# Edge counts by one block matmul per quad, and aggregation opened by a quad-wide one-hot instead of a zero matmul

A Trainium2 kernel in raw Bass, reviewed for correctness before it was run.

## The reference

~~~python
import numpy as np
import jax
import jax.numpy as jnp
def _softmax(x, axis=-1):
    return jax.nn.softmax(x, axis=axis)
def _gelu(x):
    return jax.nn.gelu(x, approximate=True)
def _silu(x):
    return jax.nn.silu(x)
def _sigmoid(x):
    return jax.nn.sigmoid(x)
def _layernorm(x, axis=-1, eps=1e-05):
    m = jnp.mean(x, axis=axis, keepdims=True)
    v = jnp.var(x, axis=axis, keepdims=True)
    return (x - m) / jnp.sqrt(v + eps)
def _scatter_add(tgt, idx, src, axis=0):
    return tgt.at[idx].add(src)
def _segment_sum(src, seg, n):
    return jax.ops.segment_sum(src, seg, n)
kernel_name = 'mk_gnn_resnorm_d1_gnn_r8_82d4e1'
def setup_inputs(seed: int=0):
    np.random.seed(seed)
    _w = jnp.asarray
    def _rec_inputs():
        import jax
        import jax.numpy as jnp
        _gk = jax.random.key(seed)
        x = -0.000202 + 1 * jax.random.normal(jax.random.fold_in(_gk, 1), (12500, 128), jnp.float32)
        src = jax.random.randint(jax.random.fold_in(_gk, 2), (200000,), 0, 12500, jnp.int32)
        dst = jax.random.randint(jax.random.fold_in(_gk, 3), (200000,), 0, 12500, jnp.int32)
        _o = jnp.argsort(dst, stable=True)
        src = src[_o]
        dst = dst[_o]
        edge_attr_42 = 0.000171677 + 1.0001 * jax.random.normal(jax.random.fold_in(_gk, 11), (200000, 42), jnp.float32)
        edge_weight = jax.random.uniform(jax.random.fold_in(_gk, 13), (200000,), jnp.float32, 0.0, 0.999998)
        node_vec = jax.random.uniform(jax.random.fold_in(_gk, 14), (12500,), jnp.float32, 0.0, 0.999994)
        return (x, src, dst, edge_attr_42, edge_weight, node_vec)
    x, src, dst, edge_attr_42, edge_weight, node_vec = _rec_inputs()
    def _L0_gnn_setup():
        import jax, jax.numpy as jnp
        import numpy as np
        NODE_EMB_DIM = 16
        NUM_REL = 10
        def _rgcn_layer(x, src, dst, edge_type, w_rel, root, bias):
            N = x.shape[0]
            seg = dst * NUM_REL + edge_type
            xs = x[src]
            sums = jax.ops.segment_sum(xs, seg, num_segments=N * NUM_REL)
            cnt = jax.ops.segment_sum(jnp.ones(seg.shape, x.dtype), seg, num_segments=N * NUM_REL)
            mean = (sums / jnp.maximum(cnt, 1.0)[:, None]).reshape(N, NUM_REL, -1)
            return jnp.einsum('nrd,rdo->no', mean, w_rel) + x @ root + bias
        key = jax.random.key(seed)
        ks = jax.random.split(key, 10)
        N, E, C = (6250, 100000, 128)
        s = 1.0 / np.sqrt(C).astype(np.float32)
        x = jax.random.normal(ks[0], (N, C), jnp.float32)
        last_update = jax.random.uniform(ks[1], (N,), jnp.float32)
        t = jax.random.uniform(ks[2], (E,), jnp.float32)
        msg = jax.random.normal(ks[3], (E, 2 * NODE_EMB_DIM + NUM_REL), jnp.float32)
        w_rel1 = jax.random.normal(ks[4], (NUM_REL, C, C), jnp.float32) * s
        root1 = jax.random.normal(ks[5], (C, C), jnp.float32) * s
        b1 = jnp.zeros((C,), jnp.float32)
        w_rel2 = jax.random.normal(ks[6], (NUM_REL, C, C), jnp.float32) * s
        root2 = jax.random.normal(ks[7], (C, C), jnp.float32) * s
        b2 = jnp.zeros((C,), jnp.float32)
        edge_index = jax.random.randint(ks[8], (2, E), 0, N, dtype=jnp.int32)
        return dict(x=x, last_update=last_update, t=t, msg=msg, w_rel1=w_rel1, root1=root1, b1=b1, w_rel2=w_rel2, root2=root2, b2=b2, edge_index=edge_index)
    _L0_gnn_all = _L0_gnn_setup()
    _L0_gnn_in = {k: v for k, v in _L0_gnn_all.items() if k in ('w_rel1', 'root1', 'b1', 'w_rel2', 'root2', 'b2')}
    del _L0_gnn_all
    return {'x': x, 'src': src, 'dst': dst, 'edge_attr_42': edge_attr_42, 'edge_weight': edge_weight, 'node_vec': node_vec, 'L0_gnn_w_rel1': _L0_gnn_in['w_rel1'], 'L0_gnn_root1': _L0_gnn_in['root1'], 'L0_gnn_b1': _L0_gnn_in['b1'], 'L0_gnn_w_rel2': _L0_gnn_in['w_rel2'], 'L0_gnn_root2': _L0_gnn_in['root2'], 'L0_gnn_b2': _L0_gnn_in['b2']}
def reference(x, src, dst, edge_attr_42, edge_weight, node_vec, L0_gnn_w_rel1, L0_gnn_root1, L0_gnn_b1, L0_gnn_w_rel2, L0_gnn_root2, L0_gnn_b2):
    import jax
    import jax.numpy as jnp
    def _L0_gnn_ref(x, last_update, t, msg, w_rel1, root1, b1, w_rel2, root2, b2, edge_index):
        import jax, jax.numpy as jnp
        import numpy as np
        NODE_EMB_DIM = 16
        NUM_REL = 10
        def _rgcn_layer(x, src, dst, edge_type, w_rel, root, bias):
            N = x.shape[0]
            seg = dst * NUM_REL + edge_type
            xs = x[src]
            sums = jax.ops.segment_sum(xs, seg, num_segments=N * NUM_REL)
            cnt = jax.ops.segment_sum(jnp.ones(seg.shape, x.dtype), seg, num_segments=N * NUM_REL)
            mean = (sums / jnp.maximum(cnt, 1.0)[:, None]).reshape(N, NUM_REL, -1)
            return jnp.einsum('nrd,rdo->no', mean, w_rel) + x @ root + bias
        src, dst = (edge_index[0], edge_index[1])
        edge_type = jnp.argmax(msg[:, NODE_EMB_DIM:-NODE_EMB_DIM], axis=1).astype(jnp.int32)
        h = jax.nn.relu(_rgcn_layer(x, src, dst, edge_type, w_rel1, root1, b1))
        return _rgcn_layer(h, src, dst, edge_type, w_rel2, root2, b2)
    edge_index = jnp.stack([src, dst])
    x = _layernorm(x + _L0_gnn_ref(x, node_vec, edge_weight, edge_attr_42, L0_gnn_w_rel1, L0_gnn_root1, L0_gnn_b1, L0_gnn_w_rel2, L0_gnn_root2, L0_gnn_b2, edge_index), axis=-1)
    return x
_drawn_inputs = setup_inputs
def setup_inputs(seed=0):
    import zlib
    import numpy as np
    out = dict(_drawn_inputs(seed))
    spreads = {'L0_gnn_b1': (0.0, 0.1), 'L0_gnn_b2': (0.0, 0.386)}
    factors = {}
    for name, (base, spread) in spreads.items():
        noise = np.random.default_rng([zlib.crc32(name.encode()), seed]).standard_normal(out[name].shape)
        drawn = base * np.exp(spread * noise) if base else spread * noise
        out[name] = jnp.asarray(drawn.astype(out[name].dtype))
    for name, factor in factors.items():
        out[name] = (out[name] * factor).astype(out[name].dtype)
    return out
~~~

## The kernel before

This version passed the check below.

Parts that the change does not touch are left out, as marked.

~~~python
import concourse.bass as bass
from concourse import mybir
from contextlib import ExitStack
F32 = mybir.dt.float32
BF16 = mybir.dt.bfloat16
I32 = mybir.dt.int32
U32 = mybir.dt.uint32
ALU = mybir.AluOpType
ACT = mybir.ActivationFunctionType
AX = mybir.AxisListType
N = 12500
E = 200000
C = 128
R = 10
MSG = 42
TYPE0 = 16
P = 128
GT = 8
GE = GT * P
NGROUP = -(-E // GE)
GPAD = 2 * 4
NG = NGROUP + GPAD
W = 96
U = 4
TURNS = NGROUP // U
FARW = 512
NFAR = -(-N // FARW)
NCOL = NFAR * FARW
SPARE = N + 100
NBLOCK = -(-N // P)
NPAIR = NBLOCK // 2
LASTN = N - (NBLOCK - 1) * P
RC = R * C
YCHUNK = [(0, 512), (512, 512), (1024, 256)]
AHEAD = 3
LAG = 2
PADDST = 1.0e6
HALF = [(0, P), (P, NGROUP - P)]
LASTE = E - (NGROUP - 1) * GE
LASTP = LASTE // GT
TE = U * GE
XR = 4
XTURNS = (NBLOCK - XR) // XR
EPS = 1e-5
assert TURNS * U == NGROUP and NPAIR * 2 == NBLOCK and LASTP * GT == LASTE
def general_path(nc, ctx, branch_sems, x, src, dst, edge_attr, w_rel1, root1, b1, w_rel2, root2, b2, out, table1, table2,
# ... lines 47 to 49 left out
    with mem:
        def sb(name, shape, dt=F32):
            return mem.enter_context(nc.sbuf_tensor("g_" + name, shape, dt))
        def sem(name):
            shared = next(free, None)
            return ctx.enter_context(nc.semaphore("g_" + name)) if shared is None else shared
# ... lines 56 to 107 left out
        S = room[:, 0:2 * GT * W].rearrange("p (q j w) -> p q j w", q=2, j=GT)
# ... lines 109 to 113 left out
        ps_look = mem.enter_context(nc.psum_tensor("g_ps_look", [P, 2, 512], F32))
        ps_agg = mem.enter_context(nc.psum_tensor("g_ps_agg", [P, 512], F32))
        ps_cnt = mem.enter_context(nc.psum_tensor("g_ps_cnt", [P, 512], F32))
        ps_y = [mem.enter_context(nc.psum_tensor(f"g_ps_y{k}", [P, 512], F32)) for k in range(3)]
        ps_root = mem.enter_context(nc.psum_tensor("g_ps_root", [P, 512], F32))
# ... lines 119 to 182 left out
        NCONST = 10
        def tiles(tab, g, n=1):
            return tab[:, bass.ds(g * GT, n * GT)]
        def load_attr(eng, i, last=False, done=None):
            done = attr_in if done is None else done
            full = U - 1 if last else U
# ... lines 189 to 206 left out
        SPANS = [(0, LAG, False), (LAG, TURNS, True)]
        def general_pool(pool):
            g_ = nc.gpsimd
            g_.memset(ident[:], 0.0).then_inc(consts_done, 1)
            pool.wait_ge(consts_done, 1)
            g_.affine_select(out=ident[:], in_=ident[:], compare_op=ALU.not_equal, fill=1.0, base=0,
# ... lines 213 to 275 left out
        def general_sp(sp):
# ... lines 277 to 304 left out
            def load_types(g, q, freed):
                if freed is not None:
                    sp.wait_ge(look_ready, freed)
                sp.dma_start(typ_oh[:, q, :], type_row[bass.ds(g, 1), :].to_broadcast([R, GE])
                             ).then_inc(typ_in[q], 16)
            def serve_turn(i, types=U, save=True, attr=True, last=False):
                for s in range(types):
                    if s == 2:
# ... lines 313 to 363 left out
        def general_act(act):
            a_ = nc.scalar
            def take_xt(b, q, n, used):
# ... lines 367 to 369 left out
                a_.copy(h_s[:, q, 0:n], ps_xt[q][:, 0:n]).then_inc(xt_done, 1)
            def take_block(l, u, q, n, first=False):
                b = u * 2 + q
                bt = b + l * NBLOCK
# ... lines 374 to 407 left out
            def next_indices(l, i, s):
# ... lines 409 to 411 left out
                give_indices(i * U + (U + s), s)
            def relu(u, last=False):
                n = P + LASTN if last else 2 * P
                a_.activation(h_s[:, :, :].rearrange("p q n -> p (q n)")[:, 0:n], acc[:, bass.ds(u * (2 * P), n)],
                              ACT.Relu).then_inc(relu_done, 1)
            def pair(u, last=False):
                relu(u, last)
                for q in range(2):
# ... lines 420 to 439 left out
            pair(NPAIR - 1, last=True)
            def copy_pair(u, last=False):
                n = P + LASTN if last else 2 * P
                act.wait_ge(fin_ready, u + 1)
# ... lines 444 to 472 left out
        def general_pe(pe):
            t_ = nc.tensor
            def turn_x(w, r, n=P, first=False):
                w, r = w + r // XR, r % XR
                q = r % 2
                pe.wait_ge(x_loaded[r], w * 16 + 16)
                if not first:
                    pe.wait_ge(xt_done, w * XR + (r - 1))
                t_.transpose(ps_xt[q][:, 0:n], x_in[0:n, r, :], ident[0:n, 0:n]).then_inc(xt_ready, 1)
            def make_block(l, u, q, n, mid=None):
                b = u * 2 + q
# ... lines 484 to 512 left out
            far = pe.value_load(flag_i[0:1, 1:2], min_val=0, max_val=1)
            def count(slot):
                for j in range(GT):
                    last = t_.matmul(counts, lhsT=hit_typ[:, slot, j, :], rhs=hit[:, slot, j, :],
                                     start=(j == 0), stop=(j == GT - 1))
                return last
            with pe.If(stream < 1):
                with pe.Fori(0, NGROUP) as g:
                    pe.wait_ge(pre_hit, g + 1)
                    count(0).then_inc(pre_ready, 1)
                with pe.If(far > 0):
                    pe.wait_ge(y_taken, 3 * NBLOCK + 3)
# ... lines 525 to 529 left out
            def make_counts(g, s):
                pe.wait_ge(hit_ready, g + 1)
                pe.wait_ge(cnt_done, g + 1)
                count(s).then_inc(cnt_ready, 1)
            def look_up(g, s):
                base = pe.value_load(row_base[0:1, bass.ds(g, 1)], min_val=0, max_val=N - 1)
# ... lines 536 to 547 left out
            def aggregate(l, i, s):
                pe.wait_ge(S_ready, i * U + (l * NGROUP + s + 1))
                pe.wait_ge(rows_in[s], i * (16 * GT) + (16 * GT * (l * TURNS + 1)))
                pe.wait_ge(agg_done, i * U + (l * NGROUP + s + 1))
# ... lines 552 to 593 left out
            for u in (NPAIR - 2, NPAIR - 1):
                pe.wait_ge(relu_done, u + 1)
                for q in range(2):
                    make_block(1, u, q, LASTN if (u == NPAIR - 1 and q) else P)
            def turn_pair(u, last=False):
                pe.wait_ge(fin_z, u + 1)
                pe.wait_ge(fin_copied, u + 1)
# ... lines 601 to 619 left out
        def general_dve(dve):
# ... lines 621 to 653 left out
            NT = NGROUP * GT
# ... lines 655 to 665 left out
            G_ = NGROUP
# ... lines 667 to 688 left out
            far = dve.value_load(flag_i[0:1, 1:2], min_val=0, max_val=1)
            def bc(ap, n, w):
                return ap.rearrange("p (n u) -> p n u", u=1).to_broadcast([P, n, w])
            def bc1(ap, n, w):
                return ap.rearrange("p (u w) -> p u w", u=1).to_broadcast([P, n, w])
            def make_hit(slot, g):
# ... lines 695 to 699 left out
            def count_window(row, g):
                return cnt[0:R, bass.ds(dve.value_load(row[0:1, bass.ds(g, 1)], min_val=0, max_val=SPARE), W)]
            def make_types(turn, chain, before, used, again=False):
                cols = bass.ds(turn * (U * GT), U * GT)
                def step(n, ins):
# ... lines 705 to 713 left out
                if not again:
                    v_.scalar_tensor_tensor(out=idx_t[:, cols], in0=idx_t[:, cols], scalar=float(R),
                                            in1=typ_t[:, cols], op0=ALU.mult, op1=ALU.add).then_inc(typed, 1)
                    dve.wait_ge(typed, turn + 1)
                dve.sem_inc(held, 1)
            def far_windows(t):
                return v_.tensor_scalar(far_d[:, :], far0[:, :], -1.0, far_t[:, bass.ds(t, 1)], ALU.mult, ALU.add)
            with dve.If(stream < 1):
# ... lines 722 to 726 left out
                with dve.Fori(0, NGROUP) as g:
# ... lines 728 to 731 left out
                    dve.wait_ge(pre_ready, g + 1)
                    v_.tensor_tensor(win, counts, win, ALU.add).then_inc(pre_done, 1)
                with dve.If(far > 0):
                    with dve.Fori(0, NT) as t:
# ... lines 736 to 739 left out
                        with dve.Fori(0, NFAR) as k:
                            dve.wait_ge(far_v[0], t * (NFAR + 1) + k + 2)
                            v_.tensor_scalar(far_hitb, iota_far[:, :], far_d[:, bass.ds(k, 1)], None,
                                             ALU.is_equal).then_inc(far_a[0], 1)
                            dve.wait_ge(far_b[0], t * NFAR + k + 1)
                            win = cnt[0:R, bass.ds(k * FARW, FARW)]
                            v_.tensor_tensor(win, ps_y[0][0:R, :], win, ALU.add).then_inc(far_v[0], 1)
            for i in range(2):
                dve.wait_ge(first_attr, i * 16 + 16)
                make_types(i, own_loop[0], i * 5, attr_used)
            for g in range(U):
                make_hit(g, g)
                make_hit_typ(g, g).then_inc(hit_ready, 1)
            def add_counts(g):
                win = count_window(row_count, g)
                dve.wait_ge(cnt_ready, g + 1)
                dve.wait_ge(cnt_done, g + 1)
                v_.tensor_tensor(win, counts, win, ALU.add).then_inc(cnt_done, 1)
            for g in range(AHEAD):
                add_counts(g)
# ... lines 760 to 766 left out
            def add_sums(l, i, s):
# ... lines 768 to 771 left out
                win = acc[:, bass.ds(base, W)]
                v_.tensor_tensor(win, sums, win, ALU.add).then_inc(agg_done, 1)
            type_onehot(0, 16)
            type_onehot(1, 16)
            dve.wait_ge(root_done, NBLOCK + 1)
            with dve.Fori(0, TURNS) as i:
                for s in range(U):
# ... lines 779 to 788 left out
                    link_in(2, i, 3 * U, 3 * s + 2, v_.reciprocal(tiles(c_t, g), cnt_e[:, :]))
                    make_S(i, s).then_inc(S_ready, 1)
                    if s < U - 2:
                        type_onehot(s % 2, i * 32 + (16 * (s // 2) + 32))
# ... lines 793 to 795 left out
                    if s:
                        add_sums(0, i, s - 1)
                    dve.wait_ge(S_ready, g + 1)
                    make_hit(s, g + U)
                    make_hit_typ(s, g + U).then_inc(hit_ready, 1)
# ... lines 801 to 812 left out
            def far_sums(l):
                v = far_v[2 + l]
                dve.wait_ge(idx_ready, (l + 1) * (NGROUP + U))
                with dve.Fori(0, NT) as t:
# ... lines 817 to 819 left out
                    with dve.Fori(0, NFAR) as k:
                        dve.wait_ge(v, t * (NFAR + 1) + k + 2)
                        v_.tensor_scalar(far_hit, iota_far[:, :], far_d[:, bass.ds(k, 1)],
                                         c_t[:, bass.ds(t, 1)], ALU.is_equal, ALU.mult).then_inc(far_a[2 + l], 1)
                        dve.wait_ge(far_b[2 + l], t * NFAR + k + 1)
                        win = acc[:, bass.ds(k * FARW, FARW)]
                        v_.tensor_tensor(win, ps_y[0][:, :], win, ALU.add).then_inc(v, 1)
                dve.wait_ge(v, NT * (NFAR + 1) + 1)
            FARSTEPS = 1 + GT * (NFAR + 5)
# ... lines 829 to 861 left out
            dve.wait_ge(root_done, 2 * NBLOCK + 1)
            def residual(u, last=False):
                dve.wait_ge(fin_out, u + 1)
                dve.wait_ge(fin_ready, u + 2)
# ... lines 866 to 870 left out
                else:
                    v_.tensor_tensor(z, ps_fin, x_in[:, 0:2, :], ALU.add).then_inc(own_loop[4], 1)
                dve.wait_ge(own_loop[4], u + 1)
                for q in range(2):
# ... lines 875 to 887 left out
            for start, end, behind in SPANS:
                with dve.Fori(start, end) as i:
                    for s in range(U):
                        g = i * U + s
                        dve.wait_ge(S_ready, g + (NGROUP - U + 1))
                        link_in(7, i, U, s, make_hit(s, g))
                        make_S(i, s).then_inc(S_ready, 1)
                        if s >= 1:
                            add_sums(1, i, s - 1)
# ... lines 897 to 916 left out
TILES = -(-E // P)
PER = 7
LAPS = NBLOCK // PER
OCTS = 2 * NBLOCK
QUADS = 2 * OCTS
TPAD = 8 * OCTS
CHUNKS = -(-TILES // P)
TWIN = 14
TCOL = TWIN * R
QWIN = 51
QCOL = QWIN * R
RN = PER * P
RING = RN + QWIN
FULLT = E // P
HALFT = E - FULLT * P
NATF = (CHUNKS - 1) * P
OFFMAX = QWIN - TWIN
TOPMAX = RN - QWIN - 3 * P
AROW = GT * MSG
assert LAPS * PER == NBLOCK and TPAD >= TILES and QUADS * 4 == TPAD and TOPMAX > P
PE_ = mybir.EngineType.PE
DVE_ = mybir.EngineType.DVE
IN_RANGE = "the flag that chooses this path is computed from the same rows and bounds them"
def gnn_kernel(nc, x, src, dst, edge_attr, w_rel1, root1, b1, w_rel2, root2, b2, out, table1, table2,
               type_row, row_scratch):
    ctx = ExitStack()
    with ctx:
        def sb(name, shape, dt=F32):
            return ctx.enter_context(nc.sbuf_tensor(name, shape, dt))
        def ps(name):
            return ctx.enter_context(nc.psum_tensor(name, [P, 512], F32))
        def sem(name):
            return ctx.enter_context(nc.semaphore(name))
# ... lines 950 to 1001 left out
        NCONST = 10
# ... lines 1003 to 1036 left out
        flag_i = sb("flag_i", [1, 1], I32)
        sorted_p = sb("sorted_p", [P, 1])
        attr = sb("attr", [P, PER, 2 * GT, MSG])
        amax = sb("amax", [P, 2 * GT])
        ahit = sb("ahit", [P, 2 * GT, R])
        typ_p = sb("typ_p", [P, 2 * GT])
        typ_a = sb("typ_a", [P, 2, P], BF16)
        idx_s = sb("idx_s", [P, PER, GT], U32)
        rows = sb("rows", [P, PER, GT, C])
        S = sb("S", [P, 2, GT, TCOL])
        hit = sb("hit", [P, 2, GT, TWIN], BF16)
        hit_typ = sb("hit_typ", [P, 2, GT * R + P], BF16)
        ring = sb("ring", [P, R, RING])
        cnt_ring = sb("cnt_ring", [R, RING])
        rc_s = sb("rc_s", [P, R])
        rc_all = sb("rc_all", [P, NBLOCK * R])
        wall = [sb(f"wall{l}", [P, R, C]) for l in range(2)]
        root = [sb(f"root{l}", [P, C]) for l in range(2)]
        x_in = sb("x_in", [P, PER, C])
        xt_s = sb("xt_s", [P, P])
        prod = sb("prod", [P, R + 4, C])
        z_s = sb("z_s", [P, C])
        h_s = sb("h_s", [P, C])
# ... lines 1060 to 1064 left out
        PLANES = [(0, R + 2), (1, R + 4)]
# ... lines 1066 to 1081 left out
        def rows_there(l, i, o, last):
            short = GT - tiles_of(2 * PER - 1, True)
            gone = (l if o % PER == PER - 1 else 0) * short + GT - tiles_of(o, last)
            return i * (2 * GT * 16) + ((l * LAPS * 2 + o // PER + 1) * GT - gone) * 16
        def bc(ap, n, w):
            return ap.rearrange("p (n u) -> p n u", u=1).to_broadcast([P, n, w])
        def bc1(ap, n, w):
            return ap.rearrange("p (u w) -> p u w", u=1).to_broadcast([P, n, w])
        def block_rows(b):
# ... lines 1091 to 1093 left out
        def _(pool):
            g_ = nc.gpsimd
            g_.memset(ident[:], 0.0).then_inc(consts_done, 1)
            pool.wait_ge(consts_done, 1)
            g_.affine_select(out=ident[:], in_=ident[:], compare_op=ALU.not_equal, fill=1.0, base=0,
# ... lines 1099 to 1104 left out
            g_.memset(eps[:], EPS).then_inc(consts_done, 1)
            g_.memset(zero_b[:], 0.0).then_inc(consts_done, 1)
            g_.memset(hit_typ[:], 0.0).then_inc(consts_done, 1)
            def gather(l, slot, j, at):
                pool.indirect_dma_start(
                    out=rows[:, slot, j, :], out_offset=None, in_=(x, htab)[l][:, :],
                    in_offset=bass.IndirectOffsetOnAxis(ap=at, axis=0)).then_inc(rows_in[slot], 16)
            pool.wait_ge(idx_done, 1)
            for o in range(PER):
# ... lines 1114 to 1136 left out
        def _(sp):
            def load_natural(ap, nat, done):
# ... lines 1139 to 1143 left out
                sp.dma_start(tile[FULLT - NATF:FULLT - NATF + 1, CHUNKS - 1, 0:HALFT],
                             ap[FULLT * P:E].rearrange("(p c) -> p c", p=1)).then_inc(done, 16)
            def load_attr(s, k, last=False):
                tile = attr[:, k, :, :].rearrange("p (s j) m -> p s (j m)", j=GT)
                if last:
# ... lines 1149 to 1222 left out
        def _(act):
# ... lines 1224 to 1246 left out
            with act.If(fast > 0):
# ... lines 1248 to 1260 left out
                def take_xt(l, b):
                    act.wait_ge(xt_ready, b + (l * NBLOCK + 1))
                    if not (l == 0 and isinstance(b, int) and b == 0):
                        act.wait_ge(y_ready, b * 3 + l * NBLOCK * 3)
                    a_.copy(xt_s[:, :], ps_misc[:, P:2 * P]).then_inc(xt_taken, 1)
                def relu(b):
                    act.wait_ge(red_done, b + 1)
# ... lines 1268 to 1270 left out
                def root_of_variance(b):
                    act.wait_ge(fin_z, b + 1)
                    a_.activation(std[:, :], mv[:, 1:2], ACT.Sqrt, bias=eps[:, 0:1]).then_inc(fin_std, 1)
                def take_block(l, b, at):
                    bb = b + l * NBLOCK
                    act.wait_ge(rc_done, bb + 1)
# ... lines 1277 to 1287 left out
                    a_.copy(ring[:, :, at * P:(at + 1) * P], zero_f[:, 0:1].rearrange("p (a u) -> p a u", a=1)
                            .to_broadcast([P, R, P])).then_inc(ring_zeroed, 1)
                for l in range(2):
                    for i, first, last in laps(act):
# ... lines 1292 to 1315 left out
        def _(pe):
# ... lines 1317 to 1327 left out
            pe.wait_ge(turn_taken, 8)
            t_.transpose(ps_misc[0:1, P:2 * P], sorted_p[:, 0:1], ident[:, :]).then_inc(row_turned, 1)
            pe.wait_ge(flags_done, 1)
            fast = pe.value_load(flag_i[0:1, 0:1], min_val=0, max_val=1)
# ... lines 1332 to 1334 left out
            with pe.If(fast > 0):
                def turn_types(s):
                    pe.wait_ge(typ_ready, s + 1)
                    for h in range(2):
                        ins = t_.matmul(ps_misc[:, h * GT:(h + 1) * GT], lhsT=typ_a[:, h, :], rhs=pick[:, :],
                                        start=True, stop=True)
                    ins.then_inc(typ_turned, 1)
                def offsets(g):
                    _, off = nc.values_load_multi_w_load_instructions(
                        off_i[0:1, bass.ds(g * GT, GT)], engines=(PE_,), min_val=0, max_val=OFFMAX,
                        skip_runtime_bounds_check_because=IN_RANGE)
                    return off
                def count(g, sl, off):
                    pe.wait_ge(hit_ready, g + 1)
                    pe.wait_ge(cnt_taken, g + 1)
                    for h in range(2):
                        t_.matmul(ps_cnt[:, h * 64:h * 64 + QWIN], lhsT=zero_b[:, 0:P], rhs=zero_b[:, 0:QWIN],
                                  start=True, stop=False)
                        for c in range(4):
                            j = 4 * h + c
                            ins = t_.matmul(ps_cnt[:, bass.ds(off[j] + h * 64, TWIN)],
                                            lhsT=hit_typ[:, sl, j * R:j * R + P], rhs=hit[:, sl, j, :],
                                            start=False, stop=(c == 3))
                    ins.then_inc(cnt_ready, 1)
                def aggregate(l, i, o, off, last):
                    g = i * (2 * PER) + (l * OCTS + o)
                    pe.wait_ge(S_ready, g + 1)
                    pe.wait_ge(rows_in[o % PER], rows_there(l, i, o, last))
                    for h in range(2):
                        pe.wait_ge(agg_taken, g * 2 + (h + 1))
                        t_.matmul(ps_agg[h][:, 0:QCOL], lhsT=zero_b[:, 0:P], rhs=zero_b[:, 0:QCOL],
                                  start=True, stop=False)
                        for c in range(4):
                            j = 4 * h + c
                            ins = t_.matmul(ps_agg[h][:, bass.ds(off[j] * R, TCOL)], lhsT=rows[:, o % PER, j, :],
                                            rhs=S[:, o % 2, j, :], start=False, stop=(c == 3))
                        ins.then_inc(agg_ready, 1)
                def turn_x(l, b, k, types=None):
                    pe.wait_ge(x_loaded[k], (b - k) // PER * 16 + (l * LAPS + 1) * 16 if isinstance(b, int) else
                               l * LAPS * 16 + types[1] * 16 + 16)
                    pe.wait_ge(xt_taken, b + (l * NBLOCK + 1))
                    if l == 0 and types[0] is not None:
                        pe.wait_ge(typ_taken, types[0])
                    t_.transpose(ps_misc[:, P:2 * P], x_in[:, k, :], ident[:, :]).then_inc(xt_ready, 1)
                def turn_counts(b, k, octs):
                    pe.wait_ge(xt_taken, b + 2)
                    pe.wait_ge(cnt_taken, octs + 1)
                    pe.sem_inc(held, 1)
                    t_.transpose(ps_misc[:, 300:300 + R], cnt_ring[:, k * P:(k + 1) * P], ident[0:R, 0:R]
                                 ).then_inc(rc_turned, 1)
                def transform(l, b, k, quads):
                    bb = b + l * NBLOCK
                    pe.wait_ge(agg_taken, quads + (l * QUADS + 2))
                    for q in range(3):
                        pe.wait_ge(y_taken, bb * 3 + (q + 1))
                        for c in range(min(4, R - 4 * q)):
                            r = 4 * q + c
                            ins = t_.matmul(ps_y[q][:, c * C:(c + 1) * C], lhsT=ring[:, r, k * P:(k + 1) * P],
                                            rhs=wall[l][:, r, :], start=True, stop=True)
                        if q == 2:
# ... lines 1395 to 1398 left out
                for l in range(2):
# ... lines 1400 to 1404 left out
                    for i, first, last in laps(pe):
                        for k in range(PER):
# ... lines 1407 to 1411 left out
                                else:
                                    pe.wait_ge(rc_done, s - 1)
                                turn_types(s + 1)
                            elif l == 0:
                                pe.wait_ge(rc_done, s - 1)
                            for h in range(2):
                                o = 2 * k + h
                                off = offsets(i * (2 * PER) + o)
                                if l == 0:
                                    count(i * (2 * PER) + o, o % 2, off)
                                aggregate(l, i, o, off, last)
                                if h == 0 and not (first and k == 0):
                                    turn_x(l, s - 1, (k - 1) % PER,
                                           (s + 2 if more else s + 1, i if k > 0 else i - 1))
                            if not (first and k == 0):
                                if k == 1 and not first:
                                    pe.wait_ge(fold_done, i + l * (LAPS - 1))
                                if l == 0:
                                    turn_counts(s - 1, (k - 1) % PER, s * 2 + 1)
# ... lines 1431 to 1438 left out
        def _(dve):
            v_ = nc.vector
            steps = [0]
            def link(ins):
                steps[0] += 1
                ins.then_inc(own, 1)
                dve.wait_ge(own, steps[0])
            v_.memset(nat_s[:, CHUNKS - 1, :].bitcast(I32), 0).then_inc(pad_set, 1)
            v_.memset(nat_d[:, CHUNKS - 1, :].bitcast(I32), int(PADDST)).then_inc(pad_set, 1)
            v_.memset(first_t[:, :].bitcast(I32), N).then_inc(pad_set, 1)
            v_.memset(last_t[:, :].bitcast(I32), N).then_inc(pad_set, 1)
# ... lines 1450 to 1453 left out
            for q, bank in enumerate(tp_bank):
                n = min(4 * P, TPAD - 4 * P * q)
                dve.wait_ge(turned, q + 1)
                ins = v_.tensor_copy(idx_t[:, 4 * P * q:4 * P * q + n], bank[:, 0:n])
                ins.then_inc(turn_taken, 1)
            dve.wait_ge(turn_taken, 4)
            dve.sem_inc(idx_done, 1)
            dve.wait_ge(dst_in, 48)
            link(v_.tensor_copy(nat_d[:, :, :], nat_d[:, :, :].bitcast(I32)))
            v_.tensor_tensor(nat_r[:, :, :], nat_d[:, :, :], nat_d[:, :, 0:1].to_broadcast([P, CHUNKS, P]),
                             ALU.subtract).then_inc(nat_ready, 1)
            rising = S[:, :, :, :].rearrange("p a j c -> p (a j c)")[:, 0:CHUNKS * (P - 1)]
            rising = rising.rearrange("p (k c) -> p k c", k=CHUNKS)
            link(v_.tensor_tensor(rising, nat_d[:, :, 1:P], nat_d[:, :, 0:P - 1], ALU.is_ge))
            link(v_.tensor_reduce(out=sorted_p[:, 0:1], in_=S[:, :, :, :].rearrange("p a j c -> p (a j c)")
                                  [:, 0:CHUNKS * (P - 1)], op=ALU.min, axis=AX.X))
            dve.sem_inc(nat_ready, 1)
            for q, bank in enumerate(tp_bank):
                n = min(4 * P, TPAD - 4 * P * q)
                dve.wait_ge(turned, 4 + q + 1)
                v_.tensor_copy(rel_t[:, 4 * P * q:4 * P * q + n], bank[:, 0:n]).then_inc(turn_taken, 1)
            dve.wait_ge(turn_taken, 8)
            link(v_.memset(rel_t[:, TILES:TPAD], PADDST))
            T = TILES
# ... lines 1478 to 1510 left out
            dve.wait_ge(row_turned, 1)
            link(v_.tensor_reduce(out=flag[:, 5:6], in_=ps_misc[0:1, P:2 * P], op=ALU.min, axis=AX.X))
            link(v_.tensor_reduce(out=flag[:, 7:8], in_=flag[:, 0:6], op=ALU.min, axis=AX.X))
            link(v_.tensor_copy(flag_i[:, 0:1], flag[:, 7:8]))
            dve.sem_inc(flags_done, 1)
            link(v_.tensor_scalar(p16[:, 8:16], p16[:, 0:8], 0.0, None, ALU.is_ge))
            link(v_.scalar_tensor_tensor(out=p16[:, 8:16], in0=p16[:, 0:8], scalar=16.0, in1=p16[:, 8:16],
                                         op0=ALU.is_lt, op1=ALU.mult))
            link(v_.tensor_copy(pick[:, :], p16[:, 8:16]))
            link(v_.tensor_tensor(p16[:, 8:16], p16[:, 8:16], p16[:, 0:8], ALU.mult))
            link(v_.tensor_reduce(out=pm[:, 0:1], in_=p16[:, 8:16], op=ALU.add, axis=AX.X))
            link(v_.tensor_scalar(spread[:, :, :], bc(iota_c[:, 0:16], 16, GT), pm[:, 0:1], -1.0, ALU.is_equal,
                                  ALU.mult))
            link(v_.tensor_copy(ps_iota[:, 0:TCOL], iota_c[:, :]))
            fast = dve.value_load(flag_i[0:1, 0:1], min_val=0, max_val=1)
            with dve.If(fast < 1):
                for done, full in ((weights_in[0], 32), (weights_in[1], 32), (bias_in, 32), (ring_clear, 1),
                                   *((s, 16) for s in attr_in + x_loaded), *((s, 16 * GT) for s in rows_in)):
                    dve.wait_ge(done, full)
                dve.sem_inc(clean, 1)
                general_dve(dve)
            with dve.If(fast > 0):
                dve.sem_inc(agg_taken, 2)
# ... lines 1534 to 1537 left out
                def make_types(s, use, k, full):
# ... lines 1539 to 1541 left out
                    dve.wait_ge(typ_step, s * 3 + 1)
                    v_.tensor_tensor(ahit[:, :, :], a, bc(amax[:, :], 2 * GT, R), ALU.is_equal).then_inc(attr_used, 1)
                    dve.wait_ge(attr_used, s + 1)
                    v_.tensor_tensor(ahit[:, :, :], ahit[:, :, :], bc1(rev_r[:, :], 2 * GT, R), ALU.mult
# ... lines 1546 to 1556 left out
                def take_types(s):
                    cols = bass.ds(s * (2 * GT), 2 * GT)
                    dve.wait_ge(typ_turned, s + 1)
                    v_.tensor_copy(typ_t[:, cols], ps_misc[:, 0:2 * GT])
                    v_.scalar_tensor_tensor(out=comb_t[:, cols], in0=rel_t[:, cols], scalar=float(R),
                                            in1=ps_misc[:, 0:2 * GT], op0=ALU.mult, op1=ALU.add
                                            ).then_inc(typ_taken, 1)
                def make_hits(g, sl):
                    cols = bass.ds(g * GT, GT)
                    v_.tensor_tensor(hit[:, sl, :, :], bc1(iota_w, GT, TWIN), bc(rel_t[:, cols], GT, TWIN),
                                     ALU.is_equal)
                    v_.tensor_tensor(hit_typ[:, sl, 0:GT * R].rearrange("p (j r) -> p j r", r=R),
                                     bc1(iota_r, GT, R), bc(typ_t[:, cols], GT, R), ALU.is_equal
                                     ).then_inc(hit_ready, 1)
                def make_S(l, g, sl):
                    if not (l == 0 and isinstance(g, int) and g < 2):
                        dve.wait_ge(agg_ready, g * 2 + (l * QUADS - 2))
                    v_.tensor_tensor(S[:, sl, :, :], bc1(ps_iota[:, 0:TCOL], GT, TCOL),
                                     bc(comb_t[:, bass.ds(g * GT, GT)], GT, TCOL), ALU.is_equal).then_inc(S_ready, 1)
                def places(g):
                    _, pos = nc.values_load_multi_w_load_instructions(
                        pos_i[0:1, bass.ds(g * 2, 2)], engines=(DVE_,), min_val=0, max_val=RN - 1,
                        skip_runtime_bounds_check_because=IN_RANGE)
                    return pos
                def add_counts(g, pos):
                    for h in range(2):
                        win = cnt_ring[:, bass.ds(pos[h], QWIN)]
                        if h == 0:
                            dve.wait_ge(cnt_ready, g + 1)
                            dve.wait_ge(cnt_taken, g + 1)
                        else:
                            dve.wait_ge(cnt_half, g + 1)
                        v_.tensor_tensor(win, ps_cnt[0:R, h * 64:h * 64 + QWIN], win, ALU.add
                                         ).then_inc(cnt_taken if h else cnt_half, 1)
                def add_sums(l, g, pos):
                    for h in range(2):
                        q = g * 2 + (l * QUADS + h)
                        win = ring[:, :, bass.ds(pos[h], QWIN)]
                        dve.wait_ge(agg_taken, q + 2)
                        dve.wait_ge(agg_ready, q + 1)
                        v_.tensor_tensor(win, ps_agg[h][:, 0:QCOL].rearrange("p (n r) -> p r n", r=R), win, ALU.add
                                         ).then_inc(agg_taken, 1)
                def fold(l, i):
                    n = i + (l * (LAPS - 1) - 1)
                    over, begin = ring[:, :, RN:RING], ring[:, :, 0:QWIN]
                    v_.tensor_tensor(cnt_ring[:, 0:QWIN], cnt_ring[:, 0:QWIN], cnt_ring[:, RN:RING], ALU.add)
                    v_.tensor_tensor(begin, begin, over, ALU.add).then_inc(fold_read, 1)
                    dve.wait_ge(fold_read, n + 1)
                    v_.memset(cnt_ring[:, RN:RING], 0.0)
                    v_.memset(over, 0.0).then_inc(fold_done, 1)
                    dve.wait_ge(fold_done, n + 1)
                def reciprocals(l, b, k):
# ... lines 1609 to 1611 left out
                    if l == 0:
                        dve.wait_ge(rc_turned, b + 1)
                        v_.tensor_scalar(rc_s[:, :], ps_misc[:, 300:300 + R], 1.0, None, ALU.max).then_inc(rc_step, 1)
                        dve.wait_ge(rc_step, b * 2 + 1)
                        v_.reciprocal(rc_s[:, :], rc_s[:, :]).then_inc(rc_step, 1)
# ... lines 1617 to 1658 left out
                for l in range(2):
                    if l == 1:
                        dve.wait_ge(ring_zeroed, NBLOCK + 4)
                    for i, first, last in laps(dve):
                        for k in range(PER):
                            s = i * PER + k
                            if k == 1 and not first:
                                dve.wait_ge(agg_taken, s * 4 + (l * QUADS + 2))
                                if l == 0:
                                    dve.wait_ge(cnt_taken, s * 2 + 1)
                                fold(l, i)
                            for h in range(2):
# ... lines 1671 to 1676 left out
                                    if l == 0:
                                        make_hits(g + 1, (o + 1) % 2)
                                    make_S(l, g + 1, (o + 1) % 2)
                                elif l == 0:
                                    make_S(1, 0, 0)
                                if h == 0 and l == 0 and not (last and k == PER - 1):
                                    take_types(s + 1)
                                pos = places(g)
                                if l == 0:
                                    add_counts(g, pos)
                                if h == 0:
                                    dve.wait_ge(ring_zeroed, s + (l * NBLOCK + 1))
                                add_sums(l, g, pos)
                                if h == 0:
                                    if l == 0 and not (last and k >= PER - 2):
                                        ahead, full = (k + 2) % PER, (k + 2) // PER
                                        tail = isinstance(i, int) and i * PER + k + 2 == NBLOCK - 1
                                        make_types(s + 2, None, ahead, (i + full) * 16 + (32 if tail else 16))
                                    if not (first and k < 2):
# ... lines 1696 to 1707 left out
_INS = ['x', 'src', 'dst', 'edge_attr_42', 'L0_gnn_w_rel1', 'L0_gnn_root1', 'L0_gnn_b1',
        'L0_gnn_w_rel2', 'L0_gnn_root2', 'L0_gnn_b2']
def kernel(**inputs):
# ... lines 1711 to 1716 left out
    for name in _INS:
        a = _np.ascontiguousarray(inputs[name])
        arrays[f"in_{name}_dram"] = a
        args.append(nc.dram_tensor(f"in_{name}_dram", a.shape, _mybir.dt.from_np(a.dtype), kind="ExternalInput").ap())
    out = nc.dram_tensor("out_0_dram", (N, C), F32, kind="ExternalOutput").ap()
    table1 = nc.dram_tensor("table1", (N * R, C), F32, kind="Internal").ap()
    table2 = nc.dram_tensor("table2", (N * R, C), F32, kind="Internal").ap()
    type_row = nc.dram_tensor("type_row", (NGROUP, GE), F32, kind="Internal").ap()
    row_scratch = nc.dram_tensor("row_scratch", (2, NGROUP), F32, kind="Internal").ap()
# ... lines 1726 to 1729 left out
~~~

## The change

The fast path clears each PSUM quad window with a matmul of zeros before it accumulates four tiles; the change removes those clearing matmuls. For counts, four tiles' type one-hots are packed at a 32-column pitch, so one matmul yields all four tile counts on the diagonal blocks. VectorE adds each block to its own quadrant of a 128-partition `cnt_ring`, and a matmul with `fourth` sums the quadrants while it turns them. For sums, the first tile of each quad gets a one-hot as wide as the whole window, so its matmul opens the accumulation group and covers every column.

~~~diff
--- before.py
+++ after.py
@@ -924,8 +924,9 @@
 TWIN = 14
 TCOL = TWIN * R
 QWIN = 51
 QCOL = QWIN * R
+SQ = QCOL + 3 * TCOL
 RN = PER * P
 RING = RN + QWIN
 FULLT = E // P
 HALFT = E - FULLT * P
@@ -1042,13 +1043,14 @@
         typ_p = sb("typ_p", [P, 2 * GT])
         typ_a = sb("typ_a", [P, 2, P], BF16)
         idx_s = sb("idx_s", [P, PER, GT], U32)
         rows = sb("rows", [P, PER, GT, C])
-        S = sb("S", [P, 2, GT, TCOL])
+        S = sb("S", [P, 2, 2 * SQ])
         hit = sb("hit", [P, 2, GT, TWIN], BF16)
-        hit_typ = sb("hit_typ", [P, 2, GT * R + P], BF16)
+        hit_typ = sb("hit_typ", [P, 2, GT, 32], BF16)
         ring = sb("ring", [P, R, RING])
-        cnt_ring = sb("cnt_ring", [R, RING])
+        cnt_ring = sb("cnt_ring", [P, RING])
+        fourth = sb("fourth", [P, R])
         rc_s = sb("rc_s", [P, R])
         rc_all = sb("rc_all", [P, NBLOCK * R])
         wall = [sb(f"wall{l}", [P, R, C]) for l in range(2)]
         root = [sb(f"root{l}", [P, C]) for l in range(2)]
@@ -1343,32 +1345,29 @@
                     _, off = nc.values_load_multi_w_load_instructions(
                         off_i[0:1, bass.ds(g * GT, GT)], engines=(PE_,), min_val=0, max_val=OFFMAX,
                         skip_runtime_bounds_check_because=IN_RANGE)
                     return off
-                def count(g, sl, off):
+                def count(g, sl):
                     pe.wait_ge(hit_ready, g + 1)
                     pe.wait_ge(cnt_taken, g + 1)
                     for h in range(2):
-                        t_.matmul(ps_cnt[:, h * 64:h * 64 + QWIN], lhsT=zero_b[:, 0:P], rhs=zero_b[:, 0:QWIN],
-                                  start=True, stop=False)
-                        for c in range(4):
-                            j = 4 * h + c
-                            ins = t_.matmul(ps_cnt[:, bass.ds(off[j] + h * 64, TWIN)],
-                                            lhsT=hit_typ[:, sl, j * R:j * R + P], rhs=hit[:, sl, j, :],
-                                            start=False, stop=(c == 3))
+                        ins = t_.matmul(ps_cnt[:, h * 64:h * 64 + 4 * TWIN],
+                                        lhsT=hit_typ[:, sl, 4 * h:4 * h + 4, :].rearrange("p c r -> p (c r)"),
+                                        rhs=hit[:, sl, 4 * h:4 * h + 4, :].rearrange("p c w -> p (c w)"),
+                                        start=True, stop=True)
                     ins.then_inc(cnt_ready, 1)
                 def aggregate(l, i, o, off, last):
                     g = i * (2 * PER) + (l * OCTS + o)
                     pe.wait_ge(S_ready, g + 1)
                     pe.wait_ge(rows_in[o % PER], rows_there(l, i, o, last))
                     for h in range(2):
                         pe.wait_ge(agg_taken, g * 2 + (h + 1))
-                        t_.matmul(ps_agg[h][:, 0:QCOL], lhsT=zero_b[:, 0:P], rhs=zero_b[:, 0:QCOL],
-                                  start=True, stop=False)
-                        for c in range(4):
-                            j = 4 * h + c
+                        t_.matmul(ps_agg[h][:, 0:QCOL], lhsT=rows[:, o % PER, 4 * h, :],
+                                  rhs=S[:, o % 2, h * SQ:h * SQ + QCOL], start=True, stop=False)
+                        for c in range(1, 4):
+                            j, at = 4 * h + c, h * SQ + QCOL + (c - 1) * TCOL
                             ins = t_.matmul(ps_agg[h][:, bass.ds(off[j] * R, TCOL)], lhsT=rows[:, o % PER, j, :],
-                                            rhs=S[:, o % 2, j, :], start=False, stop=(c == 3))
+                                            rhs=S[:, o % 2, at:at + TCOL], start=False, stop=(c == 3))
                         ins.then_inc(agg_ready, 1)
                 def turn_x(l, b, k, types=None):
                     pe.wait_ge(x_loaded[k], (b - k) // PER * 16 + (l * LAPS + 1) * 16 if isinstance(b, int) else
                                l * LAPS * 16 + types[1] * 16 + 16)
@@ -1379,10 +1378,10 @@
                 def turn_counts(b, k, octs):
                     pe.wait_ge(xt_taken, b + 2)
                     pe.wait_ge(cnt_taken, octs + 1)
                     pe.sem_inc(held, 1)
-                    t_.transpose(ps_misc[:, 300:300 + R], cnt_ring[:, k * P:(k + 1) * P], ident[0:R, 0:R]
-                                 ).then_inc(rc_turned, 1)
+                    t_.matmul(ps_misc[:, 300:300 + R], lhsT=cnt_ring[:, k * P:(k + 1) * P], rhs=fourth[:, :],
+                              start=True, stop=True).then_inc(rc_turned, 1)
                 def transform(l, b, k, quads):
                     bb = b + l * NBLOCK
                     pe.wait_ge(agg_taken, quads + (l * QUADS + 2))
                     for q in range(3):
@@ -1417,9 +1416,9 @@
                             for h in range(2):
                                 o = 2 * k + h
                                 off = offsets(i * (2 * PER) + o)
                                 if l == 0:
-                                    count(i * (2 * PER) + o, o % 2, off)
+                                    count(i * (2 * PER) + o, o % 2)
                                 aggregate(l, i, o, off, last)
                                 if h == 0 and not (first and k == 0):
                                     turn_x(l, s - 1, (k - 1) % PER,
                                            (s + 2 if more else s + 1, i if k > 0 else i - 1))
@@ -1461,12 +1460,12 @@
             dve.wait_ge(dst_in, 48)
             link(v_.tensor_copy(nat_d[:, :, :], nat_d[:, :, :].bitcast(I32)))
             v_.tensor_tensor(nat_r[:, :, :], nat_d[:, :, :], nat_d[:, :, 0:1].to_broadcast([P, CHUNKS, P]),
                              ALU.subtract).then_inc(nat_ready, 1)
-            rising = S[:, :, :, :].rearrange("p a j c -> p (a j c)")[:, 0:CHUNKS * (P - 1)]
+            rising = S[:, :, :].rearrange("p a c -> p (a c)")[:, 0:CHUNKS * (P - 1)]
             rising = rising.rearrange("p (k c) -> p k c", k=CHUNKS)
             link(v_.tensor_tensor(rising, nat_d[:, :, 1:P], nat_d[:, :, 0:P - 1], ALU.is_ge))
-            link(v_.tensor_reduce(out=sorted_p[:, 0:1], in_=S[:, :, :, :].rearrange("p a j c -> p (a j c)")
+            link(v_.tensor_reduce(out=sorted_p[:, 0:1], in_=S[:, :, :].rearrange("p a c -> p (a c)")
                                   [:, 0:CHUNKS * (P - 1)], op=ALU.min, axis=AX.X))
             dve.sem_inc(nat_ready, 1)
             for q, bank in enumerate(tp_bank):
                 n = min(4 * P, TPAD - 4 * P * q)
@@ -1516,13 +1515,18 @@
             link(v_.tensor_scalar(p16[:, 8:16], p16[:, 0:8], 0.0, None, ALU.is_ge))
             link(v_.scalar_tensor_tensor(out=p16[:, 8:16], in0=p16[:, 0:8], scalar=16.0, in1=p16[:, 8:16],
                                          op0=ALU.is_lt, op1=ALU.mult))
             link(v_.tensor_copy(pick[:, :], p16[:, 8:16]))
+            link(v_.tensor_copy(fourth[:, :], ident[:, 0:R]))
+            for c in range(1, 4):
+                link(v_.tensor_tensor(fourth[:, :], fourth[:, :], ident[:, 32 * c:32 * c + R], ALU.add))
             link(v_.tensor_tensor(p16[:, 8:16], p16[:, 8:16], p16[:, 0:8], ALU.mult))
             link(v_.tensor_reduce(out=pm[:, 0:1], in_=p16[:, 8:16], op=ALU.add, axis=AX.X))
             link(v_.tensor_scalar(spread[:, :, :], bc(iota_c[:, 0:16], 16, GT), pm[:, 0:1], -1.0, ALU.is_equal,
                                   ALU.mult))
-            link(v_.tensor_copy(ps_iota[:, 0:TCOL], iota_c[:, :]))
+            for m in range(0, QCOL, TCOL):
+                n = min(TCOL, QCOL - m)
+                link(v_.tensor_scalar(ps_iota[:, m:m + n], iota_c[:, 0:n], float(m), None, ALU.add))
             fast = dve.value_load(flag_i[0:1, 0:1], min_val=0, max_val=1)
             with dve.If(fast < 1):
                 for done, full in ((weights_in[0], 32), (weights_in[1], 32), (bias_in, 32), (ring_clear, 1),
                                    *((s, 16) for s in attr_in + x_loaded), *((s, 16 * GT) for s in rows_in)):
@@ -1564,31 +1568,45 @@
                 def make_hits(g, sl):
                     cols = bass.ds(g * GT, GT)
                     v_.tensor_tensor(hit[:, sl, :, :], bc1(iota_w, GT, TWIN), bc(rel_t[:, cols], GT, TWIN),
                                      ALU.is_equal)
-                    v_.tensor_tensor(hit_typ[:, sl, 0:GT * R].rearrange("p (j r) -> p j r", r=R),
+                    v_.tensor_tensor(hit_typ[:, sl, :, 0:R],
                                      bc1(iota_r, GT, R), bc(typ_t[:, cols], GT, R), ALU.is_equal
                                      ).then_inc(hit_ready, 1)
                 def make_S(l, g, sl):
                     if not (l == 0 and isinstance(g, int) and g < 2):
                         dve.wait_ge(agg_ready, g * 2 + (l * QUADS - 2))
-                    v_.tensor_tensor(S[:, sl, :, :], bc1(ps_iota[:, 0:TCOL], GT, TCOL),
-                                     bc(comb_t[:, bass.ds(g * GT, GT)], GT, TCOL), ALU.is_equal).then_inc(S_ready, 1)
+                    comb = comb_t[:, bass.ds(g * GT, GT)].rearrange("p (q c) -> p q c", c=4)
+                    hot = S[:, sl, :].rearrange("p (q w) -> p q w", q=2)
+                    v_.tensor_tensor(hot[:, :, 0:QCOL], bc1(ps_iota[:, 0:QCOL], 2, QCOL),
+                                     comb[:, :, 0:1].to_broadcast([P, 2, QCOL]), ALU.is_equal)
+                    for h in range(2):
+                        ins = v_.tensor_tensor(hot[:, h, QCOL:SQ].rearrange("p (c w) -> p c w", w=TCOL),
+                                               bc1(ps_iota[:, 0:TCOL], 3, TCOL), bc(comb[:, h, 1:4], 3, TCOL),
+                                               ALU.is_equal)
+                    ins.then_inc(S_ready, 1)
                 def places(g):
                     _, pos = nc.values_load_multi_w_load_instructions(
                         pos_i[0:1, bass.ds(g * 2, 2)], engines=(DVE_,), min_val=0, max_val=RN - 1,
                         skip_runtime_bounds_check_because=IN_RANGE)
                     return pos
-                def add_counts(g, pos):
+                def tile_places(g):
+                    _, off = nc.values_load_multi_w_load_instructions(
+                        off_i[0:1, bass.ds(g * GT, GT)], engines=(DVE_,), min_val=0, max_val=OFFMAX,
+                        skip_runtime_bounds_check_because=IN_RANGE)
+                    return off
+                def add_counts(g, pos, off):
                     for h in range(2):
-                        win = cnt_ring[:, bass.ds(pos[h], QWIN)]
                         if h == 0:
                             dve.wait_ge(cnt_ready, g + 1)
                             dve.wait_ge(cnt_taken, g + 1)
                         else:
                             dve.wait_ge(cnt_half, g + 1)
-                        v_.tensor_tensor(win, ps_cnt[0:R, h * 64:h * 64 + QWIN], win, ALU.add
-                                         ).then_inc(cnt_taken if h else cnt_half, 1)
+                        for c in range(4):
+                            win = cnt_ring[32 * c:32 * c + R, bass.ds(pos[h] + off[4 * h + c], TWIN)]
+                            at = h * 64 + c * TWIN
+                            ins = v_.tensor_tensor(win, ps_cnt[32 * c:32 * c + R, at:at + TWIN], win, ALU.add)
+                        ins.then_inc(cnt_taken if h else cnt_half, 1)
                 def add_sums(l, g, pos):
                     for h in range(2):
                         q = g * 2 + (l * QUADS + h)
                         win = ring[:, :, bass.ds(pos[h], QWIN)]
@@ -1682,9 +1700,9 @@
                                 if h == 0 and l == 0 and not (last and k == PER - 1):
                                     take_types(s + 1)
                                 pos = places(g)
                                 if l == 0:
-                                    add_counts(g, pos)
+                                    add_counts(g, pos, tile_places(g))
                                 if h == 0:
                                     dve.wait_ge(ring_zeroed, s + (l * NBLOCK + 1))
                                 add_sums(l, g, pos)
                                 if h == 0:
~~~

## The check

The check is the build for the chip, then a run in the instruction-level simulator with its race detector on. The run must end, and the outputs must be finite and agree with the reference within bounds. The ways it can end:

A. it passes
B. a data race: two accesses to the same memory (SBUF, PSUM or DRAM) that nothing orders, a PSUM bank conflict among them
C. a semaphore race: a wait that different increments can meet, or an increment or clear that is not ordered with a wait and can change what the wait sees
D. deadlock or hang: instructions wait on each other for ever, whether the build finds the cycle, the simulator stops, or the run times out
E. NaN or inf turns up in an output or on the way
F. wrong values: finite, but they differ from the reference by more than the check allows
G. a read of memory that was never written or still holds another tile's data, or an access out of bounds
H. the build refuses the kernel: no space, an operand or instruction that the hardware rules do not allow, or a check of the builder such as low-precision accumulation
I. the chip stops the program with an error

## The review, before the run

**Aggregation window (least trusted).** The opening matmul writes `ps_agg[h][:, 0:QCOL]` with `rhs=S[:, o % 2, h * SQ:h * SQ + QCOL]`. It no longer uses `off[4 * h]`, so it is right only if that offset is always 0.
- `rel_t` is relative to the tile's own first row, `pos` has one entry per quad, and `OFFMAX = QWIN - TWIN` bounds offsets inside a quad. All of this fits a window based at the quad's first tile. The computation of `off_i` is not shown.
- The group is otherwise sound. `start=True` covers 510 columns, within the 512-column bank, and the three later matmuls land at `off * R` up to 370 + 140 = 510. Every column they add to has its written-bit set, as the Trainium skill's PSUM page requires.

**S layout.** SQ = 510 + 420 = 930.
- `make_S` fills `hot[:, :, 0:QCOL]` and, for each half, `QCOL:SQ` as 3 × 140. PE reads `h * SQ + QCOL + (c - 1) * TCOL`, which is the same place.
- Only the last of the three writes increments `S_ready`, so the count per octet is unchanged. In-order completion on VectorE is already relied on in `make_hits` and `fold`.
- Slot reuse still waits for both halves of octet g−2 on `agg_ready`.
- The scratch use needs 13 × 127 = 1651 of 3720 elements.

**ps_iota.** Pieces at 0, 140, 280 and 420 (the last 90 wide) give 0..509, each linked. It takes 2040 bytes of one bank. The visible bank names total eight, so it appears to own its bank.

**Padding.** Pad rows have rel near 1e6, so comb stays under 2^24 and matches nothing in 0..509. Stale gathered rows were already multiplied by zero before.

**Counts.** Output row 32c + r, column 14c + w is tile 4h + c's count.
- VectorE reads `ps_cnt[32 * c:32 * c + R, at:at + TWIN]`, exactly the diagonal. Columns reach 64 + 56 = 120.
- Pad columns 10..31 of `hit_typ` stay zero from the whole-tensor memset, and their product rows are never read.
- The second half's `start=True` clears only bits; the first half is already finished.

**Ordering on ps_cnt and cnt_ring.** PE waits `cnt_taken >= g + 1`. VectorE increments `cnt_half` and `cnt_taken` once each, on the fourth add. The four adds touch separate quadrants. The second half may overlap the first, but it waits `cnt_half`.
- The largest column end is 895 + 37 + 14 = 946, under RING = 947.
- Each window is a part of the old 51-wide one, so it makes no new overlap with the block that PE turns.

**Operand rules.** Each add has one PSUM and one SBUF input, starting in the same quadrant at 0, 32, 64 or 96. The different-quadrant hang on the skill's VectorE page does not arise.

**Turning counts.** `fourth[32c + r, r] = 1` from columns 0, 32, 64 and 96 of `ident`; the matmul gives [128, 10] as before. `fourth` is linked before any `hit_ready`, which PE waits for first. The counts are small integers and exact.

The matmul now reads all 128 partitions of `cnt_ring`, including ten-to-thirty-one of each quadrant. `fold` uses `cnt_ring[:, ...]`, so it widened automatically. The initial clear and the per-block clear are not shown. A clear written as `0:R` would leave NaN, but with the old [R, RING] shape a full slice is the natural form.

**Registers.** `tile_places` loads eight offsets on VectorE beside two positions, and PE already carries a similar load. `off_i` is read by PE after `flags_done`, so it is finished by then.

**Space.** S grows by 5920 bytes per partition, `hit_typ` by 192 and `fourth` by 40. `cnt_ring` costs the same per partition. The visible tensors leave room, but the full sum cannot be made from what is shown.

Chances: A 0.80, B 0.02, C 0.01, D 0.01, E 0.02, F 0.05, G 0.03, H 0.05, I 0.01.

Forecast: A

## The result

The version passed the check. It also gave the right result on a Trainium2 chip.

## Which parts matter

Each of these was run through the same check:

- the change without its part at lines 1568 to 1575 (from `v_.tensor_tensor(hit_typ[:, sl, 0:GT * R].rearrange("p (j r) -> p j r"`) of the kernel before: was refused by the build ("IndexError: slice (Some(0), Some(80), None) for dimension 2 is out of range [0, 8] for [128, 2, 8, 32] /   line 1737, in kernel: gnn_kernel(nc, *args, out, table1, table2, type_row, row_scratch) /   line 1437, in gnn_kernel: @blk.vector")

## Why

The version passed, so the lines below are reasons it holds. One run with a part left out is shown, and it settles only one of them.

**Opening the sum window.** The zero matmul is gone, so the first tile must cover all 510 columns: `rhs=S[:, o % 2, h * SQ:h * SQ + QCOL], start=True`. `make_S` compares the full width through `bc1(ps_iota[:, 0:QCOL], 2, QCOL)`. The `ps_iota` loop fills pieces of 140, 140, 140 and 90 columns.
- The first tile's own window is 140 columns, so columns 140 to 509 get zeros there. The later tiles add onto them, ending at most at 370 + 140 = 510.
- Had the opener been only `TCOL` wide, columns that no later tile reached would have kept whatever the bank held before, and `add_sums` reads all 510. After the first octet that is an older octet's sums (not run).

**The dropped offset.** The opener always writes at column 0, while `add_counts` still uses `off[4 * h + c]` for c = 0. The two agree only if each quad's first offset is 0. The code for `off_i` is not printed. A nonzero value in a real tile would move its sums to other rows, which the passing values speak against.
- TILES is 1563 and TPAD is 1568, so the last octet has five pad tiles, and the first tile of its second quad is one of them. Its `comb` is near 1e7, exact in fp32, and matches nothing in 0..509. Its offset is therefore harmless.

**Counts on the diagonal.** A pitch of 32 puts tile c's types at partitions 32c to 32c + 9, and its positions are at columns 14c to 14c + 13. `ps_cnt[32 * c:32 * c + R, at:at + TWIN]` reads that block. An off-diagonal block would pair one tile's types with another tile's rows (not run).

The run without the part at lines 1568 to 1575 kept the old flat slice and the old `make_S`, and was refused over the slice: "slice (Some(0), Some(80), None) for dimension 2 is out of range [0, 8]". It shows that the layout of `hit_typ` and its writer must change together. It says nothing about values.

**Summing the quadrants.** `fourth` has ones at rows 32c + r and zeros elsewhere, so one matmul adds the four quadrants and turns them. With only `ident[:, 0:R]`, three tiles of four would be lost from the counts (not run).

The matmul reads all 128 partitions of `cnt_ring`, so rows 10 to 31 of each quadrant must be finite, and all quadrants must be cleared on every lap. `fold` uses `cnt_ring[:, ...]` and so covers them. The first clear and the per-block clear are not printed. The ring is used for 14 laps, so a clear of ten rows would leave NaN or old counts (not run).

**Order.** `count` waits `cnt_taken >= g + 1`, and VectorE raises it once per octet, on the last of the second half's four adds. `S_ready` rises once, on the last of three writes. An increment on every one of these instructions would let PE run ahead (not run).
- `make_hits(g + 1, ...)` reuses the `hit` slot of octet g − 1. VectorE has already waited for that octet's `cnt_ready` in `add_counts(g - 1, ...)`.
- `make_S` waits `agg_ready` for both halves of octet g − 2.

**Not settled.** No run shows that the fast path was the one taken. With 200000 sorted random edges on 12500 nodes, a tile spans about 8 rows against `TWIN` = 14 and a quad about 32 against `QWIN` = 51, so it is very likely. Neither the first offsets nor the clears were tested apart, and nothing shown measures speed.

## On a chip

By the Trainium skill's PSUM page, two engines on one bank and quadrant at once raise an error and mostly give wrong data. The chip result reported above was right, so no such fault showed on these inputs; that does not rule out one that depends on timing. Other inputs are covered by nothing shown, and neither is the path for a flag of 0 if, as is very likely, the flag was 1.

## The review in hindsight

The forecast was right. What decided it was working the two new layouts through with numbers: the opener covers 510 columns and the later windows end at 510 at most, and each VectorE add reads exactly the diagonal block. The single increment per octet was also checked against the waits.

The review named the opener's missing `off[4 * h]` as the least trusted place. It left that open only because the code for `off_i` is not printed, and it did the same with the clears of `cnt_ring`. Both were reasonable, and the pass fits both guesses.

Two gaps are real but small. The review did not follow the reuse of the two `hit` and `hit_typ` slots, which `cnt_ready` closes one octet earlier. It also never asked whether the inputs take the fast path. If they did not, most of the changed code would not have run, and a pass would have meant little. The spans of about 8 and 32 rows against 14 and 51 make the fast path very likely, though no run shows it.

## What to carry to other kernels

When a clearing matmul is removed, check that the matmul which now opens the group writes every column that is read afterwards, and that it lands at the offset the old one allowed for. When a buffer changes shape, check every writer and reader with it, and change those written for the old shape: the run that kept an old slice was refused at the build, but an old slice that still fits the new shape would not meet that bounds check. When one instruction becomes several, count the increments again: here they stay at one, on the last instruction, which rests on VectorE finishing its instructions in order.
